# A change to a kernel

A Trainium2 kernel in Tile for eight cores. Each change is traced through the code before it is run; then its result is given, and at the end why.

## The inputs

From the reference program:

~~~python
kernel_name = 'mk_recurrent_d1_jaxref_r4_25e84b'
~~~

The reference program's inputs, by name, type and shape, before any split over the cores:

~~~text
L0_attn_hidden_states: bfloat16 [4, 512, 1024]
L0_attn_in_proj_w: bfloat16 [10304, 1024]
L0_attn_conv_weight: bfloat16 [6144, 4]
L0_attn_conv_bias: bfloat16 [6144]
L0_attn_dt_bias: bfloat16 [64]
L0_attn_A_log: bfloat16 [64]
L0_attn_D: bfloat16 [64]
L0_attn_norm_weight: bfloat16 [4096]
L0_attn_out_proj_w: bfloat16 [1024, 4096]
L0_ffn_W_res: bfloat16 [16, 1024]
L0_ffn_W_pre: bfloat16 [4, 1024]
L0_ffn_W_post: bfloat16 [4, 1024]
L0_ffn_H_res_base: bfloat16 [4, 4]
L0_ffn_H_pre_base: bfloat16 [4]
L0_ffn_H_post_base: bfloat16 [4]
L0_ffn_gate: bfloat16 [1]
L0_ffn_W_branch: bfloat16 [256, 256]
~~~

## The kernel

This version passes the check below. Parts that the changes do not touch are left out, as marked.

~~~python
import concourse.bass as bass
from concourse import mybir
from concourse.kernels.custom_comms.mesh import (
    tile_mesh_allgather_device,
    tile_mesh_alltoall_device,
)
BF = mybir.dt.bfloat16
F16 = mybir.dt.float16
F32 = mybir.dt.float32
AF = mybir.ActivationFunctionType
ALU = mybir.AluOpType
AX = mybir.AxisListType
GROUPS = [list(range(8))]
NB = 4
NC = 4
NT = NB * NC
def input_shard_spec():
    return {}
def kernel(tc, ins, outs):
    nc = tc.nc
    x_d = ins["L0_attn_hidden_states"][:, :, :].flatten_outer_dims()
    win = ins["L0_attn_in_proj_w"]
    cw = ins["L0_attn_conv_weight"]
    cb = ins["L0_attn_conv_bias"]
    dtb = ins["L0_attn_dt_bias"]
    alog = ins["L0_attn_A_log"]
    dD = ins["L0_attn_D"]
    nw_d = ins["L0_attn_norm_weight"]
    wo_d = ins["L0_attn_out_proj_w"]
    wres, wpre, wpost = ins["L0_ffn_W_res"], ins["L0_ffn_W_pre"], ins["L0_ffn_W_post"]
    hres, hpre, hpost = ins["L0_ffn_H_res_base"], ins["L0_ffn_H_pre_base"], ins["L0_ffn_H_post_base"]
    gate_d, wb_d = ins["L0_ffn_gate"], ins["L0_ffn_W_branch"]
    out = outs[0][:, :, :].flatten_outer_dims()
    pid = nc.partition_id()
    ch = pid // 2
    dh = pid % 2
    ds = bass.ds
    from contextlib import ExitStack
    es = ExitStack()
    with es, nc.allow_low_precision(reason="bf16 matmul operands"), nc.allow_non_contiguous_dma(reason="small parameter loads"):
        cp = es.enter_context(tc.sbuf_pool(name="const", bufs=1))
# ... lines 42 to 45 left out
        xr = ep.tile([128, NT, 1024], BF, name="xr")
        xTs = [cp.tile([128, 8, 512], BF, name=f"xT{b}") for b in range(NB)]
        wzT = cp.tile([128, 8, 512], BF, name="wzT")
        wxT = cp.tile([128, 8, 768], BF, name="wxT")
        w32T = cp.tile([128, 8, 32], BF, name="w32T")
        r2 = cp.tile([128, 4], F32, name="r2")
        mhalf = cp.tile([128, 4], F32, name="mhalf")
        nc.vector.memset(mhalf[:], -0.5)
        def bcast(ap_1d, n):
            return ap_1d.unsqueeze(0).to_broadcast([128, n])
        def load_w(dst, row0, n):
            for j in range(n):
                nc.sync.dma_start_transpose(out=dst[:, :, j * 128:(j + 1) * 128], in_=win[ds(row0 + j * 128, 128), :])
        rsa = cp.tile([128, NT], F32, name="rsa")
        mva = cp.tile([128, NT, 2], F32, name="mva")
        ves = {}
        def ln_stats(tt):
            src = xr[:, tt, :]
            st = wk.tile([128, 2, 6], F32, name="st", bufs=4)
            for i in range(2):
                nc.vector.bn_stats(out=st[:, i, :], in_=src[:, i * 512:(i + 1) * 512])
            mv, rs = mva[:, tt, :], rsa[:, tt:tt + 1]
            nc.vector.bn_aggr(out=mv, in_=st[:].rearrange("p a b -> p (a b)"))
            ve = wk.tile([128, 1], F32, name="ve", bufs=4)
            nc.vector.tensor_scalar(ve[:], mv[:, 1:2], 1e-5, None, ALU.add)
            nc.gpsimd.tensor_tensor(rs, ve[:], mhalf[:, 0:1], ALU.pow)
        def ln_apply(tt):
            src, mv, rs = xr[:, tt, :], mva[:, tt, :], rsa[:, tt:tt + 1]
            nb = wk.tile([128, 1], F32, name="nb", bufs=4)
            nc.vector.scalar_tensor_tensor(nb[:], mv[:, 0:1], -1.0, rs, ALU.mult, ALU.mult)
            nc.scalar.activation(src, src, AF.Identity, bias=nb[:], scale=rs)
        def ln_trans(tt):
            tp = ps.tile([128, 8, 128], BF, name="sp", bufs=2)
            for k in range(8):
                nc.tensor.transpose(tp[:, k, :], xr[:, tt, k * 128:(k + 1) * 128], ident[:])
            for eng, k0 in ((nc.vector.tensor_copy, 0), (nc.scalar.copy, 4)):
                eng(xTs[0][:, k0:k0 + 4, tt * 128:(tt + 1) * 128], tp[:, k0:k0 + 4, :])
        def ln_tile(tt):
            ln_stats(tt)
            ln_apply(tt)
            nc.sync.dma_start_transpose(out=xTs[tt // 4][:, :, tt % 4 * 128:(tt % 4 + 1) * 128], in_=xr[:, tt, :])
        hxs, szs = {}, {}
        def silu2(dst, p, scale):
            th = wk.tile([128, 512], F32, name="th", bufs=2)
            nc.scalar.activation(th[:], p, AF.Tanh, scale=scale)
            nc.vector.scalar_tensor_tensor(dst, th[:], 1.0, p, ALU.add, ALU.mult)
        def proj_z(b):
            sz = wk.tile([128, 4, 512], BF, name="sz", bufs=3)
            szs[b] = sz
            for c in range(4):
                p = ps.tile([128, 512], F32, name="mm", bufs=2)
                for k in range(8):
                    nc.tensor.matmul(p[:], lhsT=xTs[b][:, k, c * 128:c * 128 + 128], rhs=wzT[:, k, :], start=(k == 0), stop=(k == 7))
                silu2(sz[:, c, :], p[:], 0.5)
                yield
        def proj_x(b):
            hx = wk.tile([128, 6, 515], BF, name="hx", bufs=3)
            hxs[b] = hx
            nc.gpsimd.memset(hx[:, :, 0:3], 0.0)
            for a in (4, 5, 0, 1, 2, 3):
                p = ps.tile([128, 512], F32, name="mm", bufs=2)
                for k in range(8):
                    nc.tensor.matmul(p[:], lhsT=wxT[:, k, a * 128:(a + 1) * 128], rhs=xTs[b][:, k, :], start=(k == 0), stop=(k == 7))
                nc.scalar.copy(hx[:, a, 3:515], p[:])
                yield
        w32 = ep.tile([32, 1024], BF, name="w32")
        identf = cp.tile([128, 128], F32, name="identf")
        ident = cp.tile([128, 128], BF, name="ident")
        base_b = cp.tile([128, 24], BF, name="base_b")
        order = es.enter_context(ExitStack())
        order.enter_context(tc.manual_schedule(engines={mybir.EngineType.PE, mybir.EngineType.SP}))
        with tc.manual_schedule():
            for tt in range(4):
                nc.scalar.dma_start(out=xr[:, tt, :], in_=x_d[tt * 128:(tt + 1) * 128, :])
            load_w(wzT[:], pid * 512, 4)
            nc.gpsimd.memset(identf[:], 0.0)
            nc.gpsimd.affine_select(out=identf[:], in_=identf[:], compare_op=ALU.not_equal, fill=1.0, base=0, pattern=[[-1, 128]], channel_multiplier=1)
            nc.vector.tensor_copy(ident[:], identf[:])
            nc.gpsimd.dma_start(out=w32[24:32, :], in_=win[ds(10240 + pid * 8, 8), :])
            nc.gpsimd.dma_start(out=w32[0:8, :], in_=wres[ds(dh * 8, 8), :])
            nc.gpsimd.dma_start(out=w32[8:16, :], in_=wres[ds(8 - dh * 8, 8), :])
            nc.gpsimd.dma_start(out=w32[16:20, :], in_=wpre[:, :])
            nc.gpsimd.dma_start(out=w32[20:22, :], in_=wpost[ds(dh * 2, 2), :])
            nc.gpsimd.dma_start(out=w32[22:24, :], in_=wpost[ds(2 - dh * 2, 2), :])
            cwt = cp.tile([128, 6, 4], BF, name="cwt")
            nc.scalar.dma_start(out=cwt[:, 4, :], in_=cw[ds(4096 + pid * 128, 128), :])
            nc.scalar.dma_start(out=cwt[:, 5, :], in_=cw[ds(5120 + pid * 128, 128), :])
            cb_bc = cp.tile([128, 2], BF, name="cb_bc")
            nc.scalar.dma_start(out=cb_bc[:, 0:1], in_=cb[ds(4096 + pid * 128, 128)].unsqueeze(1))
            nc.scalar.dma_start(out=cb_bc[:, 1:2], in_=cb[ds(5120 + pid * 128, 128)].unsqueeze(1))
            nc.scalar.dma_start(out=cwt[:, 0:4, :], in_=cw[ds(pid * 512, 512), :].rearrange("(a p) k -> p a k", p=128))
            cb_row = cp.tile([1, 512], BF, name="cb_row")
            nc.scalar.dma_start(out=cb_row[:], in_=cb[ds(pid * 512, 512)].unsqueeze(0))
            dtb_b = cp.tile([128, 8], BF, name="dtb_b")
            nc.scalar.dma_start(out=dtb_b[:], in_=bcast(dtb[ds(pid * 8, 8)], 8))
            alog_b = cp.tile([128, 8], BF, name="alog_b")
            nc.scalar.dma_start(out=alog_b[:], in_=bcast(alog[ds(pid * 8, 8)], 8))
            dD_b = cp.tile([128, 8], BF, name="dD_b")
            nc.scalar.dma_start(out=dD_b[:], in_=bcast(dD[ds(pid * 8, 8)], 8))
            gate_b = cp.tile([128, 1], BF, name="gate_b")
            nc.scalar.dma_start(out=gate_b[:], in_=bcast(gate_d[:], 1))
            nw_c = cp.tile([128, 4], BF, name="nw_c")
            nc.scalar.dma_start(out=nw_c[:], in_=nw_d[ds(pid * 512, 512)].rearrange("(a p) -> p a", p=128))
            wb = cp.tile([128, 2, 256], BF, name="wb")
            nc.scalar.dma_start(out=wb[:], in_=wb_d[:, :].rearrange("(a p) c -> p a c", p=128))
            zg = proj_z(0)
            ln_stats(0)
            ln_stats(1)
            ln_apply(0)
            ln_trans(0)
            ln_stats(2)
            ln_apply(1)
            next(zg)
            ln_trans(1)
            ln_stats(3)
            ln_apply(2)
            next(zg)
            ln_trans(2)
            ln_apply(3)
            next(zg)
            ln_trans(3)
            for tt in range(4, 8):
                nc.sync.dma_start(out=xr[:, tt, :], in_=x_d[tt * 128:(tt + 1) * 128, :])
            load_w(wxT[:, :, 512:640], 8192 + pid * 128, 1)
            load_w(wxT[:, :, 640:768], 9216 + pid * 128, 1)
            load_w(wxT[:, :, 0:256], 4096 + pid * 512, 2)
            for tt in range(8, 12):
                nc.sync.dma_start(out=xr[:, tt, :], in_=x_d[tt * 128:(tt + 1) * 128, :])
            load_w(wxT[:, :, 256:512], 4096 + pid * 512 + 256, 2)
            for tt in range(12, NT):
                nc.sync.dma_start(out=xr[:, tt, :], in_=x_d[tt * 128:(tt + 1) * 128, :])
            nc.sync.dma_start_transpose(out=w32T[:], in_=w32[:])
            nc.gpsimd.dma_start(out=base_b[:, 0:8], in_=bcast(hres[ds(dh * 2, 2), :].flatten(), 8))
            nc.gpsimd.dma_start(out=base_b[:, 8:16], in_=bcast(hres[ds(2 - dh * 2, 2), :].flatten(), 8))
            nc.gpsimd.dma_start(out=base_b[:, 16:20], in_=bcast(hpre[:], 4))
            nc.gpsimd.dma_start(out=base_b[:, 20:22], in_=bcast(hpost[ds(dh * 2, 2)], 2))
            nc.gpsimd.dma_start(out=base_b[:, 22:24], in_=bcast(hpost[ds(2 - dh * 2, 2)], 2))
            next(zg)
        xnos = {}
        onesf = cp.tile([128, 128], F32, name="onesf")
        nc.vector.memset(onesf[:], 1.0)
        upperf = cp.tile([128, 128], F32, name="upperf")
        nc.gpsimd.affine_select(out=upperf[:], in_=onesf[:], compare_op=ALU.is_ge, fill=0.0, base=0, pattern=[[1, 128]], channel_multiplier=-1)
        ones1 = cp.tile([1, 128], BF, name="ones1")
        nc.vector.memset(ones1[:], 1.0)
        cwh = cp.tile([128, 24], BF, name="cwh")
        nc.vector.tensor_scalar(cwh[:], cwt[:].rearrange("p a k -> p (a k)"), 0.5, None, ALU.mult)
        cdiag = cp.tile([128, 6, 4, 128], BF, name="cdiag")
        identb = lambda n: ident[:].unsqueeze(1).to_broadcast([128, n, 128])
        for lo, hi, eng in ((16, 24, nc.vector), (0, 4, nc.gpsimd), (4, 8, nc.gpsimd), (8, 12, nc.gpsimd), (12, 16, nc.gpsimd)):
            eng.tensor_tensor(cdiag[:].rearrange("p a k c -> p (a k) c")[:, lo:hi, :], identb(hi - lo), cwh[:, lo:hi].unsqueeze(2).to_broadcast([128, hi - lo, 128]), ALU.mult)
        cbh = cp.tile([1, 512], BF, name="cbh")
        nc.vector.tensor_scalar(cbh[:], cb_row[:], 0.5, None, ALU.mult)
        cbf = cp.tile([128, 2], F32, name="cbf")
        nc.vector.tensor_scalar(cbf[:], cb_bc[:], 0.5, None, ALU.mult)
        ddiag = cp.tile([128, 8, 128], BF, name="ddiag")
        nc.gpsimd.tensor_tensor(ddiag[:], identb(8), dD_b[:].unsqueeze(2).to_broadcast([128, 8, 128]), ALU.mult)
        nwf = cp.tile([128, 4], F32, name="nwf")
        nc.vector.tensor_scalar(nwf[:], nw_c[:], 0.5, None, ALU.mult)
        dmask = cp.tile([128, 8], F32, name="dmask")
        nc.vector.tensor_reduce(dmask[:], identf[:].rearrange("p (q h) -> p h q", h=8), AX.X, ALU.add)
        cmask = cp.tile([128, 2], F32, name="cmask")
        nc.vector.tensor_reduce(cmask[:], identf[:].rearrange("p (g c h) -> p c g h", g=8, c=2), AX.XY, ALU.add)
        gsel = cp.tile([128, 8], F32, name="gsel")
        nc.vector.tensor_reduce(gsel[:], identf[:].rearrange("p (g e) -> p g e", g=8), AX.X, ALU.add)
        glo = cp.tile([128, 2], F32, name="glo")
        nc.vector.tensor_tensor(glo[:, 0:1], gsel[:, 0:1], gsel[:, 1:2], ALU.add)
        nc.vector.scalar_tensor_tensor(glo[:, 1:2], gsel[:, 2:3], -1.0, gsel[:, 3:4], ALU.mult, ALU.subtract)
        dm16 = cp.tile([64, 8, 128], F16, name="dm16")
        nc.vector.tensor_copy(dm16[:], dmask[0:64, :].unsqueeze(2).to_broadcast([64, 8, 128]))
        lE = cp.tile([128, NT, 128], F16, name="lE")
        nc.gpsimd.memset(lE[:, 0, :], 0.0)
        nc.gpsimd.affine_select(out=lE[:, 0, :], in_=lE[:, 0, :], compare_op=ALU.not_equal, fill=1.0, base=-64, pattern=[[-1, 64], [0, 2]], channel_multiplier=1)
        nc.vector.tensor_copy(lE[64:128, 1:NT, :], lE[64:128, 0, :].unsqueeze(1).to_broadcast([64, NT - 1, 128]))
        rEs = []
        em = cp.tile([128, 128], F16, name="em")
        nc.gpsimd.memset(em[:], 0.0)
        nc.gpsimd.affine_select(out=em[:], in_=em[:], compare_op=ALU.is_ge, fill=-60000.0, base=64, pattern=[[1, 64], [0, 2]], channel_multiplier=-1)
        for i in range(2):
            rE = cp.tile([128, 8, 128], F16, name=f"rE{i}")
            nc.vector.tensor_copy(rE[64:128], em[64:128, :].unsqueeze(1).to_broadcast([64, 8, 128]))
            rEs.append(rE)
        ecum = cp.tile([128, NT, 8], F32, name="ecum")
        dec = cp.tile([128, NT, 8], F32, name="dec")
        wvb = cp.tile([128, NT, 8], BF, name="wvb")
        V = cp.tile([64, 8, 128], F16, name="V")
        lgts = []
        def decays():
            dtp = ps.tile([128, NT, 32], F32, name="aux", bufs=1)
            for tt in range(NT):
                for k in range(8):
                    nc.tensor.matmul(dtp[:, tt, :], lhsT=xTs[tt // 4][:, k, tt % 4 * 128:(tt % 4 + 1) * 128], rhs=w32T[:, k, :], start=(k == 0), stop=(k == 7))
            yield
            lgt = cp.tile([128, NT, 24], F32, name="lgt")
            nc.vector.tensor_copy(lgt[:], dtp[:, :, 0:24])
            lgts.append(lgt)
            dtx = ep.tile([128, NT, 8], F32, name="dtx")
            nc.vector.tensor_tensor(dtx[:], dtp[:, :, 24:32], dtb_b[:].unsqueeze(1).to_broadcast([128, NT, 8]), ALU.add)
            dtv = ep.tile([128, NT, 8], F32, name="dtv")
            nc.scalar.activation(dtv[:], dtx[:], AF.Softplus)
            lnd = ep.tile([128, NT, 8], F32, name="lnd")
            nc.vector.tensor_scalar(lnd[:], dtv[:], 1e-19, None, ALU.max)
            nc.scalar.activation(lnd[:], lnd[:], AF.Ln)
            nc.vector.tensor_tensor(lnd[:], lnd[:], dtx[:], ALU.min)
            negA = cp.tile([128, 8], F32, name="negA")
            nc.scalar.activation(negA[:], alog_b[:], AF.Exp)
            av = ep.tile([128, NT, 8], F32, name="av")
            nc.vector.scalar_tensor_tensor(av[:], dtv[:], -1.0, negA[:].unsqueeze(1).to_broadcast([128, NT, 8]), ALU.mult, ALU.mult)
            nc.vector.tensor_scalar(av[:], av[:], -70.0, None, ALU.max)
            avf = av[:].rearrange("p t h -> p (t h)")
            lndf = lnd[:].rearrange("p t h -> p (t h)")
            a4 = wk.tile([128, 8, 4, 16], F32, name="y", bufs=2)
            nc.vector.tensor_copy(a4[:], av[:].rearrange("p (q c) h -> p q (c h)", c=2).unsqueeze(2).to_broadcast([128, 8, 4, 16]))
            l4 = wk.tile([128, 8, 4, 16], F32, name="S", bufs=2)
            nc.gpsimd.memset(l4[:], 0.0)
            nc.vector.tensor_scalar(l4[:, :, 2:4, :], lnd[:].rearrange("p (q c) h -> p q (c h)", c=2).unsqueeze(2).to_broadcast([128, 8, 2, 16]), -1.0, None, ALU.mult)
            for half in range(2):
                yield
                c4 = ps.tile([64, 4, 128], F32, name=("aux", "yd")[half], bufs=1)
                for j in range(4):
                    q = half * 4 + j
                    nc.tensor.matmul(c4[:, j, :], lhsT=a4[:, q, :, :].rearrange("p g e -> p (g e)"), rhs=upperf[:], start=True, stop=False)
                    nc.tensor.matmul(c4[:, j, :], lhsT=l4[:, q, :, :].rearrange("p g e -> p (g e)"), rhs=identf[:], start=False, stop=True)
                hi = wk.tile([64, 4, 128], F16, name="xs", bufs=2)
                nc.vector.tensor_copy(hi[:], c4[:])
                lo = wk.tile([64, 4, 128], F16, name="xw", bufs=2)
                nc.vector.tensor_tensor(lo[:], c4[:], hi[:], ALU.subtract)
                tv = wk.tile([64, 4, 128], F16, name="yn", bufs=2)
                nc.vector.tensor_scalar(tv[:], lo[:], gsel[0:64, 1:2], glo[0:64, 1:2], ALU.mult, ALU.add)
                nc.vector.scalar_tensor_tensor(V[:, half * 4:half * 4 + 4, :], hi[:], gsel[0:64, 0:1], tv[:], ALU.mult, ALU.add)
                nc.vector.tensor_scalar(tv[:], lo[:], gsel[0:64, 3:4], glo[0:64, 0:1], ALU.mult, ALU.add)
                nc.vector.scalar_tensor_tensor(tv[:], hi[:], gsel[0:64, 2:3], tv[:], ALU.mult, ALU.add)
                for c2 in range(2):
                    nc.vector.tensor_scalar(lE[0:64, half * 8:half * 8 + 8, :].rearrange("p (q c) s -> p q c s", c=2)[:, :, c2, :], tv[:], cmask[0:64, c2:c2 + 1], None, ALU.mult)
            yield
            cum = ps.tile([128, 128], F32, name="yo", bufs=1)
            nc.tensor.matmul(cum[:], lhsT=upperf[:], rhs=avf, start=True, stop=True)
            cums = ep.tile([128, 128], F32, name="cums")
            nc.vector.tensor_copy(cums[:], cum[:])
            nc.scalar.activation(ecum[:].rearrange("p t h -> p (t h)"), cums[:], AF.Exp)
            yield
            tot = ps.tile([128, 128], F32, name="xc", bufs=1)
            nc.tensor.matmul(tot[:], lhsT=onesf[:], rhs=avf, start=True, stop=True)
            nc.scalar.activation(dec[:].rearrange("p t h -> p (t h)"), tot[:], AF.Exp)
            wv = ep.tile([128, NT, 8], F32, name="wv")
            wvf = wv[:].rearrange("p t h -> p (t h)")
            nc.vector.tensor_tensor(wvf, tot[:], cums[:], ALU.subtract)
            nc.vector.tensor_tensor(wvf, wvf, lndf, ALU.add)
            nc.scalar.activation(wvb[:].rearrange("p t h -> p (t h)"), wvf, AF.Exp)
        bcs, gms, btoks, sends, recvs = {}, {}, {}, {}, {}
        def bc_conv(b):
            hx = hxs[b]
            bcT = []
            for a in (4, 5):
                p = ps.tile([128, 512], F32, name="mm", bufs=2)
                for k in range(4):
                    nc.tensor.matmul(p[:], lhsT=cdiag[:, a, k, :], rhs=hx[:, a, k:k + 512], start=(k == 0), stop=(k == 3))
                th = wk.tile([128, 512], F32, name="th", bufs=2)
                nc.scalar.activation(th[:], p[:], AF.Tanh, bias=cbf[:, a - 4:a - 3])
                nc.gpsimd.tensor_scalar(th[:], th[:], 1.0, None, ALU.add)
                t = wk.tile([128, 512], BF, name=f"bc{a}")
# ... lines 307 to 309 left out
        def bc_scores(b):
            BT, CT = bcs[b]
            gp = ps.tile([128, 4, 128], F32, name="yo", bufs=1)
            for c in range(4):
                nc.tensor.matmul(gp[:, c, :], lhsT=BT[:, c * 128:(c + 1) * 128], rhs=CT[:, c * 128:(c + 1) * 128], start=True, stop=True)
            gm = wk.tile([128, 4, 128], BF, name="gm")
            nc.vector.tensor_tensor(gm[:], gp[:], upperf[:].unsqueeze(1).to_broadcast([128, 4, 128]), ALU.mult)
            gms[b] = gm
        def bc_tok(b):
            BT, CT = bcs[b]
            bt = ps.tile([128, 4, 128], BF, name="aux", bufs=1)
            for c in range(3):
                nc.tensor.transpose(bt[:, c, :], BT[:, c * 128:(c + 1) * 128], ident[:])
            btok = wk.tile([128, 3, 128], BF, name="btok")
            nc.scalar.copy(btok[:], bt[:, 0:3, :])
            btoks[b] = btok
        xss, Es, yns, Ss, Sbs, xws = {}, {}, {}, {}, {}, {}
        def p1(t):
# ... lines 328 to 333 left out
            E = wk.tile([128, 8, 128], BF, name="E", bufs=2)
            for hf in range(2):
                sp = ps.tile([128, 512], F32, name="sp", bufs=2)
# ... lines 337 to 339 left out
            xc = ps.tile([128, 512], F32, name="xc", bufs=1)
# ... lines 341 to 344 left out
            xs = wk.tile([128, 512], BF, name="xs", bufs=2)
            silu2(xs[:], xc[:], 1.0)
            xss[t] = xs
            if c < 3:
                xw = wk.tile([128, 512], BF, name="xw", bufs=2)
                nc.gpsimd.tensor_tensor(xw[:].rearrange("p (h q) -> p h q", h=8), xs[:].rearrange("p (h q) -> p h q", h=8), wvb[:, t, :].unsqueeze(2).to_broadcast([128, 8, 64]), ALU.mult)
                xws[t] = xw
        def pm(t):
            E = Es[t]
            nc.vector.tensor_tensor(E[:], E[:], gms[t // 4][:, t % 4, :].unsqueeze(1).to_broadcast([128, 8, 128]), ALU.mult)
        def p2(t):
            b, c = t // 4, t % 4
            BT, CT = bcs[b]
            E, xs = Es[t], xss[t]
            y = wk.tile([128, 512], F32, name="y", bufs=2)
            if c > 0:
                yo = ps.tile([128, 512], F32, name="yo", bufs=1)
                nc.tensor.matmul(yo[:], lhsT=CT[:, c * 128:(c + 1) * 128], rhs=Sbs[t - 1][:], start=True, stop=True)
                nc.vector.tensor_tensor(y[:].rearrange("p (h q) -> p h q", h=8), yo[:].rearrange("p (h q) -> p h q", h=8), ecum[:, t, :].unsqueeze(2).to_broadcast([128, 8, 64]), ALU.mult)
            yd = ps.tile([128, 512], F32, name="yd", bufs=1)
# ... lines 365 to 371 left out
            sq = wk.tile([128, 512], BF, name="sq", bufs=1)
            ss = wk.tile([128, 1], F32, name="ss", bufs=4)
            nc.scalar.activation(sq[:], y[:], AF.Square, accum_out=ss[:])
            rs = wk.tile([128, 1], F32, name="rsg", bufs=4)
            nc.gpsimd.tensor_scalar(rs[:], ss[:], 1.0 / 512, 1e-5, ALU.mult, ALU.add)
            nc.gpsimd.tensor_tensor(rs[:], rs[:], mhalf[:, 0:1], ALU.pow)
            yn = wk.tile([128, 512], BF, name="yn", bufs=2)
            nc.vector.scalar_tensor_tensor(yn[:], y[:], rs[:], szs[b][:, c, :], ALU.mult, ALU.mult)
            yns[t] = yn
        def p2s(t):
# ... lines 382 to 384 left out
            dS = ps.tile([128, 512], F32, name="yo", bufs=1)
            nc.tensor.matmul(dS[:], lhsT=btoks[b][:, c, :], rhs=xws[t][:], start=True, stop=True)
            Sn = wk.tile([128, 512], F32, name="S", bufs=2)
            if c == 0:
                nc.scalar.copy(Sn[:], dS[:])
            else:
                Sd = wk.tile([128, 512], F32, name="Sd", bufs=1)
# ... lines 392 to 394 left out
            Sb = wk.tile([128, 512], BF, name="Sb", bufs=2)
            nc.gpsimd.tensor_copy(Sb[:], Sn[:])
            Sbs[t] = Sb
        def p3(t):
            b, c = t // 4, t % 4
            if c == 0:
                sends[b] = late.tile([128, 8, 4, 128], BF, name="send", bufs=1)
            send, yn = sends[b], yns[t]
            tp = ps.tile([128, 4, 128], BF, name="aux", bufs=1)
# ... lines 404 to 408 left out
            if c == 3:
                recv = cp.tile([128, 8, 512], BF, name=f"xT{b}")
# ... lines 411 to 413 left out
        Pg = cp.tile([128, 4, 2, 4], BF, name="Pg")
        pq = cp.tile([128, 4, 2, 4], BF, name="pq")
        idg = cp.tile([128, 128], BF, name="idg")
        def ffn_mix():
            gs = cp.tile([128, 1], F32, name="gs")
# ... lines 419 to 421 left out
            g1 = cp.tile([128, 1], F32, name="g1")
            nc.vector.tensor_scalar(g1[:], gs[:], -1.0, 1.0, ALU.mult, ALU.add)
            nc.vector.tensor_scalar(idg[:], ident[:], g1[:], None, ALU.mult)
            L = cp.tile([128, 4, 24], F32, name="L")
            for b in range(NB):
                xn = cp.tile([128, 1024], BF, name=f"xno{b}")
# ... lines 428 to 430 left out
            r2a = cp.tile([128, NT], F32, name="r2a")
# ... lines 432 to 439 left out
            pp = cp.tile([128, 4, 2, 4], F32, name="pp")
            pv = L[:, :, 16:24].rearrange("p b (w n) -> p b w n", w=2)
            mx = cp.tile([128, 4, 2], F32, name="mx")
# ... lines 443 to 445 left out
            sm = cp.tile([128, 4, 2], F32, name="sm")
# ... lines 447 to 451 left out
            Z = cp.tile([128, 4, 4, 4], F32, name="Z")
            zs = [128, 4, 4, 4]
            nc.vector.tensor_scalar(Z[:], L[:, :, 0:16].rearrange("p b (i j) -> p b i j", i=4), 10.0, None, ALU.mult)
            m4 = cp.tile([128, 4, 4], F32, name="m4")
            s4 = cp.tile([128, 4, 4], F32, name="s4")
            P = cp.tile([128, 4, 4, 4], F32, name="P")
# ... lines 458 to 480 left out
        def ffn_out(b):
            xn = xnos[b]
            xp = ps.tile([128, 2, 2, 128], F32, name="mm", bufs=2)
            dgp = cp.tile([128, 2, 4, 128], BF, name="dgp", bufs=1)
# ... lines 485 to 490 left out
            dgm = cp.tile([128, 2, 4, 128], BF, name="dg", bufs=1)
            nc.vector.tensor_tensor(dgm[:].rearrange("p i n t -> p (i n) t"), identb(8), Pg[:, b, :, :].rearrange("p i n -> p (i n)").unsqueeze(2).to_broadcast([128, 8, 128]), ALU.mult)
            xpT = cp.tile([128, 2, 2, 128], BF, name="xpT", bufs=1)
            nc.scalar.copy(xpT[:], xp[:])
            gp = ps.tile([128, 512], F32, name="mm", bufs=2)
            for i in range(2):
                o = gp[:, i * 256:(i + 1) * 256]
                for n in range(4):
                    nc.tensor.matmul(o, lhsT=dgm[:, i, n, :], rhs=xn[:, n * 256:(n + 1) * 256], start=(n == 0), stop=False)
                nc.tensor.matmul(o, lhsT=idg[:], rhs=xn[:, ds(dh * 512 + i * 256, 256)], start=False, stop=False)
                for a in range(2):
                    nc.tensor.matmul(o, lhsT=xpT[:, i, a, :], rhs=wb[:, a, :], start=False, stop=(a == 1))
            sg = cp.tile([128, 512], BF, name="sg", bufs=2)
            silu2(sg[:], gp[:], 0.5)
            sgs[b] = sg
            yield
        def load_wo():
            woT = late.tile([128, 32, 512], BF, name="woT")
            for j in range(4):
                nc.sync.dma_start_transpose(out=woT[:, :, j * 128:(j + 1) * 128], in_=wo_d[ds(dh * 512 + j * 128, 128), :])
            return woT
        outs_sb = {}
        def out_proj(b, keep):
            p = ps.tile([128, 512], F32, name="mm", bufs=2)
            recv = recvs[b]
            for kk in range(32):
                g, a = kk // 4, kk % 4
                nc.tensor.matmul(p[:], lhsT=recv[:, g, a * 128:(a + 1) * 128], rhs=woT[:, kk, :], start=(kk == 0), stop=(kk == 31))
                if kk % 8 == 7 and kk < 31:
                    yield
            if keep is None:
                outs_sb[b] = p[:]
                final(b)
            else:
                nc.scalar.copy(keep, p[:])
                outs_sb[b] = keep
            yield
        def final(b):
            xo = late.tile([128, 512], BF, name="xol", bufs=1)
            nc.gpsimd.dma_start(out=xo[:], in_=x_d[ds(ch * 128 + b * 512, 128), ds(dh * 512, 512)])
            t = wk.tile([128, 512], F32, name="th", bufs=2)
            nc.vector.scalar_tensor_tensor(t[:], outs_sb[b], 0.5, sgs[b][:], ALU.mult, ALU.mult)
            res = late.tile([128, 512], BF, name="res", bufs=1)
            nc.vector.tensor_tensor(res[:], t[:], xo[:], ALU.add)
            gat = cp.tile([128, 8, 512], BF, name=f"xT{b % 3}")
            tile_mesh_allgather_device(tc, gat[:], res[:], "R p f -> S p R f", replica_groups=GROUPS)
            nc.sync.dma_start(
                out=out[b * 512:(b + 1) * 512, :].rearrange("(c p) (h f) -> p c h f", p=128, h=2),
                in_=gat[:].rearrange("p (c h) f -> p c h f", h=2),
            )
        def late_work():
            ob = wk.tile([128, 3, 512], F32, name="hx", bufs=3)
            yield from out_proj(0, ob[:, 0, :])
            yield from out_proj(1, ob[:, 1, :])
            yield from ffn_out(0)
            final(0)
            yield from ffn_out(1)
            final(1)
            yield from ffn_out(2)
            yield from ffn_out(3)
            yield from out_proj(2, None)
        from itertools import chain
        def step(g, n=1):
            for _ in range(n):
                if next(g, "end") == "end":
                    return
        def drain(g):
            for _ in g:
                pass
        tail = iter(range(4, NT))
        for _ in proj_x(0):
            for tt in (next(tail, None), next(tail, None)):
                if tt is not None:
                    ln_tile(tt)
        fill = chain(proj_x(1), proj_z(1), proj_x(2), proj_z(2), proj_x(3), proj_z(3), late_work())
        dg_ = decays()
        mix = ffn_mix()
        step(dg_)
        step(fill, 3)
        step(mix)
        for _ in dg_:
            step(fill)
            step(mix)
        early_stack.close()
        late = es.enter_context(tc.sbuf_pool(name="late", bufs=1, reuse_waits="tile"))
        woT = load_wo()
        step(mix, 10)
        step(fill)
        bc_conv(0)
        p1(0)
        step(fill)
        bc_scores(0)
        bc_tok(0)
        pm(0)
        counts = [2, 2, 2, 2] + [2, 2, 2, 2] + [2, 2, 2, 3] + [3, 3, 3, 2]
        for t in range(NT):
            b, c = t // 4, t % 4
            n = counts[t]
            if c == 3 and b < 3:
                bc_conv(b + 1)
            if t < NT - 1:
                p1(t + 1)
            step(fill)
            n -= 1
            p2(t)
            if n > 0:
                step(fill)
                n -= 1
            p2s(t)
            if c == 3 and b < 3:
                bc_scores(b + 1)
            if t < NT - 1:
                pm(t + 1)
            if t > 0:
                p3(t - 1)
            step(fill, n)
            if c == 3 and b < 3:
                bc_tok(b + 1)
            step(mix, 10)
        step(fill)
        p3(NT - 1)
        drain(fill)
        drain(out_proj(3, None))
~~~

## The check

Each version is built for the chip and then run in the instruction-level simulator with its race detector on. The run must end, and the outputs must be finite and agree with the reference within bounds. A version can fail by a data race, a semaphore race, a deadlock, NaN or inf, wrong values, a read of memory that it has not written, or a refusal by the build. The simulator fills memory that was never written with NaN and refuses most reads of bytes that still belong to an earlier tile. Tile gives a tile its slot at its first write; tiles of one tag take their slots in the order in which the code first writes them, while other ready work may be reordered; a deadlock over slots is found when the kernel is built.

## Change 1, to the kernel above

~~~diff
--- before.py
+++ after.py
@@ -80,22 +80,22 @@
                 nc.tensor.transpose(tp[:, k, :], xr[:, tt, k * 128:(k + 1) * 128], ident[:])
             for eng, k0 in ((nc.vector.tensor_copy, 0), (nc.scalar.copy, 4)):
                 eng(xTs[0][:, k0:k0 + 4, tt * 128:(tt + 1) * 128], tp[:, k0:k0 + 4, :])
-        def ln_tile(tt):
-            ln_stats(tt)
-            ln_apply(tt)
+        def ln_out(tt):
             nc.sync.dma_start_transpose(out=xTs[tt // 4][:, :, tt % 4 * 128:(tt % 4 + 1) * 128], in_=xr[:, tt, :])
         hxs, szs = {}, {}
         def silu2(dst, p, scale):
             th = wk.tile([128, 512], F32, name="th", bufs=2)
             nc.scalar.activation(th[:], p, AF.Tanh, scale=scale)
             nc.vector.scalar_tensor_tensor(dst, th[:], 1.0, p, ALU.add, ALU.mult)
-        def proj_z(b):
+        def proj_z(b, split=False):
             sz = wk.tile([128, 4, 512], BF, name="sz", bufs=3)
             szs[b] = sz
             for c in range(4):
                 p = ps.tile([128, 512], F32, name="mm", bufs=2)
                 for k in range(8):
                     nc.tensor.matmul(p[:], lhsT=xTs[b][:, k, c * 128:c * 128 + 128], rhs=wzT[:, k, :], start=(k == 0), stop=(k == 7))
+                if split:
+                    yield
                 silu2(sz[:, c, :], p[:], 0.5)
                 yield
         def proj_x(b):
@@ -112,119 +112,179 @@
         identf = cp.tile([128, 128], F32, name="identf")
         ident = cp.tile([128, 128], BF, name="ident")
         base_b = cp.tile([128, 24], BF, name="base_b")
+        cwt = cp.tile([128, 6, 4], BF, name="cwt")
+        cb_bc = cp.tile([128, 2], BF, name="cb_bc")
+        cb_row = cp.tile([1, 512], BF, name="cb_row")
+        dtb_b = cp.tile([128, 8], BF, name="dtb_b")
+        alog_b = cp.tile([128, 8], BF, name="alog_b")
+        dD_b = cp.tile([128, 8], BF, name="dD_b")
+        gate_b = cp.tile([128, 1], BF, name="gate_b")
+        nw_c = cp.tile([128, 4], BF, name="nw_c")
+        wb = cp.tile([128, 2, 256], BF, name="wb")
+        onesf = cp.tile([128, 128], F32, name="onesf")
+        upperf = cp.tile([128, 128], F32, name="upperf")
+        ones1 = cp.tile([1, 128], BF, name="ones1")
+        cwh = cp.tile([128, 24], BF, name="cwh")
+        cdiag = cp.tile([128, 6, 4, 128], BF, name="cdiag")
+        cbh = cp.tile([1, 512], BF, name="cbh")
+        cbf = cp.tile([128, 2], F32, name="cbf")
+        ddiag = cp.tile([128, 8, 128], BF, name="ddiag")
+        nwf = cp.tile([128, 4], F32, name="nwf")
+        dmask = cp.tile([128, 8], F32, name="dmask")
+        cmask = cp.tile([128, 2], F32, name="cmask")
+        gsel = cp.tile([128, 8], F32, name="gsel")
+        glo = cp.tile([128, 2], F32, name="glo")
+        dm16 = cp.tile([64, 8, 128], F16, name="dm16")
+        lE = cp.tile([128, NT, 128], F16, name="lE")
+        em = cp.tile([128, 128], F16, name="em")
+        rEs = [cp.tile([128, 8, 128], F16, name=f"rE{i}") for i in range(2)]
+        identb = lambda n: ident[:].unsqueeze(1).to_broadcast([128, n, 128])
+        xnos = {}
+        def cdiag_part(eng, lo, hi):
+            eng.tensor_tensor(cdiag[:].rearrange("p a k c -> p (a k) c")[:, lo:hi, :], identb(hi - lo), cwh[:, lo:hi].unsqueeze(2).to_broadcast([128, hi - lo, 128]), ALU.mult)
+        def small_loads():
+            nc.gpsimd.dma_start(out=cwt[:, 4, :], in_=cw[ds(4096 + pid * 128, 128), :])
+            yield
+            nc.gpsimd.dma_start(out=cwt[:, 5, :], in_=cw[ds(5120 + pid * 128, 128), :])
+            yield
+            nc.gpsimd.dma_start(out=cb_bc[:, 0:1], in_=cb[ds(4096 + pid * 128, 128)].unsqueeze(1))
+            yield
+            nc.gpsimd.dma_start(out=cb_bc[:, 1:2], in_=cb[ds(5120 + pid * 128, 128)].unsqueeze(1))
+            yield
+            nc.gpsimd.dma_start(out=cwt[:, 0:4, :], in_=cw[ds(pid * 512, 512), :].rearrange("(a p) k -> p a k", p=128))
+            yield
+            nc.gpsimd.dma_start(out=cb_row[:], in_=cb[ds(pid * 512, 512)].unsqueeze(0))
+            yield
+            nc.gpsimd.dma_start(out=dtb_b[:], in_=bcast(dtb[ds(pid * 8, 8)], 8))
+            yield
+            nc.gpsimd.dma_start(out=alog_b[:], in_=bcast(alog[ds(pid * 8, 8)], 8))
+            yield
+            nc.gpsimd.dma_start(out=base_b[:, 0:8], in_=bcast(hres[ds(dh * 2, 2), :].flatten(), 8))
+            yield
+            nc.gpsimd.dma_start(out=base_b[:, 8:16], in_=bcast(hres[ds(2 - dh * 2, 2), :].flatten(), 8))
+            yield
+            nc.gpsimd.dma_start(out=base_b[:, 16:20], in_=bcast(hpre[:], 4))
+            yield
+            nc.gpsimd.dma_start(out=base_b[:, 20:22], in_=bcast(hpost[ds(dh * 2, 2)], 2))
+            yield
+            nc.gpsimd.dma_start(out=base_b[:, 22:24], in_=bcast(hpost[ds(2 - dh * 2, 2)], 2))
+            yield
+            nc.gpsimd.dma_start(out=dD_b[:], in_=bcast(dD[ds(pid * 8, 8)], 8))
+            yield
+            nc.gpsimd.dma_start(out=gate_b[:], in_=bcast(gate_d[:], 1))
+            yield
+            nc.gpsimd.dma_start(out=nw_c[:], in_=nw_d[ds(pid * 512, 512)].rearrange("(a p) -> p a", p=128))
+            yield
+            nc.gpsimd.dma_start(out=wb[:], in_=wb_d[:, :].rearrange("(a p) c -> p a c", p=128))
+            yield
+        def pool_consts():
+            for a in range(4):
+                cdiag_part(nc.gpsimd, a * 4, a * 4 + 4)
+                yield
+            for h in range(0, 8, 4):
+                nc.gpsimd.tensor_tensor(ddiag[:, h:h + 4, :], identb(4), dD_b[:, h:h + 4].unsqueeze(2).to_broadcast([128, 4, 128]), ALU.mult)
+                yield
+            for h in range(0, 8, 4):
+                nc.gpsimd.tensor_copy(dm16[:, h:h + 4, :], dmask[0:64, h:h + 4].unsqueeze(2).to_broadcast([64, 4, 128]))
+                yield
+            for q in range(1, NT, 3):
+                nc.gpsimd.tensor_copy(lE[64:128, q:q + 3, :], lE[64:128, 0, :].unsqueeze(1).to_broadcast([64, 3, 128]))
+                yield
+            for rE in rEs:
+                for h in range(0, 8, 4):
+                    nc.gpsimd.tensor_copy(rE[64:128, h:h + 4, :], em[64:128, :].unsqueeze(1).to_broadcast([64, 4, 128]))
+                    yield
         order = es.enter_context(ExitStack())
         order.enter_context(tc.manual_schedule(engines={mybir.EngineType.PE, mybir.EngineType.SP}))
         with tc.manual_schedule():
             for tt in range(4):
                 nc.scalar.dma_start(out=xr[:, tt, :], in_=x_d[tt * 128:(tt + 1) * 128, :])
             load_w(wzT[:], pid * 512, 4)
+            for tt in range(4, 8):
+                nc.sync.dma_start(out=xr[:, tt, :], in_=x_d[tt * 128:(tt + 1) * 128, :])
+            load_w(wxT[:, :, 512:640], 8192 + pid * 128, 1)
+            load_w(wxT[:, :, 640:768], 9216 + pid * 128, 1)
+            load_w(wxT[:, :, 0:128], 4096 + pid * 512, 1)
+            for tt in range(8, 12):
+                nc.sync.dma_start(out=xr[:, tt, :], in_=x_d[tt * 128:(tt + 1) * 128, :])
+            load_w(wxT[:, :, 128:512], 4096 + pid * 512 + 128, 3)
+            for tt in range(12, NT):
+                nc.sync.dma_start(out=xr[:, tt, :], in_=x_d[tt * 128:(tt + 1) * 128, :])
+            nc.vector.memset(onesf[:], 1.0)
+            nc.vector.memset(ones1[:], 1.0)
             nc.gpsimd.memset(identf[:], 0.0)
             nc.gpsimd.affine_select(out=identf[:], in_=identf[:], compare_op=ALU.not_equal, fill=1.0, base=0, pattern=[[-1, 128]], channel_multiplier=1)
-            nc.vector.tensor_copy(ident[:], identf[:])
+            nc.gpsimd.affine_select(out=upperf[:], in_=onesf[:], compare_op=ALU.is_ge, fill=0.0, base=0, pattern=[[1, 128]], channel_multiplier=-1)
             nc.gpsimd.dma_start(out=w32[24:32, :], in_=win[ds(10240 + pid * 8, 8), :])
             nc.gpsimd.dma_start(out=w32[0:8, :], in_=wres[ds(dh * 8, 8), :])
             nc.gpsimd.dma_start(out=w32[8:16, :], in_=wres[ds(8 - dh * 8, 8), :])
             nc.gpsimd.dma_start(out=w32[16:20, :], in_=wpre[:, :])
             nc.gpsimd.dma_start(out=w32[20:22, :], in_=wpost[ds(dh * 2, 2), :])
             nc.gpsimd.dma_start(out=w32[22:24, :], in_=wpost[ds(2 - dh * 2, 2), :])
-            cwt = cp.tile([128, 6, 4], BF, name="cwt")
-            nc.scalar.dma_start(out=cwt[:, 4, :], in_=cw[ds(4096 + pid * 128, 128), :])
-            nc.scalar.dma_start(out=cwt[:, 5, :], in_=cw[ds(5120 + pid * 128, 128), :])
-            cb_bc = cp.tile([128, 2], BF, name="cb_bc")
-            nc.scalar.dma_start(out=cb_bc[:, 0:1], in_=cb[ds(4096 + pid * 128, 128)].unsqueeze(1))
-            nc.scalar.dma_start(out=cb_bc[:, 1:2], in_=cb[ds(5120 + pid * 128, 128)].unsqueeze(1))
-            nc.scalar.dma_start(out=cwt[:, 0:4, :], in_=cw[ds(pid * 512, 512), :].rearrange("(a p) k -> p a k", p=128))
-            cb_row = cp.tile([1, 512], BF, name="cb_row")
-            nc.scalar.dma_start(out=cb_row[:], in_=cb[ds(pid * 512, 512)].unsqueeze(0))
-            dtb_b = cp.tile([128, 8], BF, name="dtb_b")
-            nc.scalar.dma_start(out=dtb_b[:], in_=bcast(dtb[ds(pid * 8, 8)], 8))
-            alog_b = cp.tile([128, 8], BF, name="alog_b")
-            nc.scalar.dma_start(out=alog_b[:], in_=bcast(alog[ds(pid * 8, 8)], 8))
-            dD_b = cp.tile([128, 8], BF, name="dD_b")
-            nc.scalar.dma_start(out=dD_b[:], in_=bcast(dD[ds(pid * 8, 8)], 8))
-            gate_b = cp.tile([128, 1], BF, name="gate_b")
-            nc.scalar.dma_start(out=gate_b[:], in_=bcast(gate_d[:], 1))
-            nw_c = cp.tile([128, 4], BF, name="nw_c")
-            nc.scalar.dma_start(out=nw_c[:], in_=nw_d[ds(pid * 512, 512)].rearrange("(a p) -> p a", p=128))
-            wb = cp.tile([128, 2, 256], BF, name="wb")
-            nc.scalar.dma_start(out=wb[:], in_=wb_d[:, :].rearrange("(a p) c -> p a c", p=128))
-            zg = proj_z(0)
+            nc.sync.dma_start_transpose(out=w32T[:], in_=w32[:])
+            nc.vector.tensor_copy(ident[:], identf[:])
+            nc.vector.tensor_reduce(dmask[:], identf[:].rearrange("p (q h) -> p h q", h=8), AX.X, ALU.add)
+            nc.vector.tensor_reduce(cmask[:], identf[:].rearrange("p (g c h) -> p c g h", g=8, c=2), AX.XY, ALU.add)
+            nc.vector.tensor_reduce(gsel[:], identf[:].rearrange("p (g e) -> p g e", g=8), AX.X, ALU.add)
+            nc.vector.tensor_tensor(glo[:, 0:1], gsel[:, 0:1], gsel[:, 1:2], ALU.add)
+            nc.vector.scalar_tensor_tensor(glo[:, 1:2], gsel[:, 2:3], -1.0, gsel[:, 3:4], ALU.mult, ALU.subtract)
+            loads, consts, zg = small_loads(), pool_consts(), proj_z(0, True)
+            def one(g):
+                return next(g, "end") != "end"
             ln_stats(0)
             ln_stats(1)
+            one(loads)
             ln_apply(0)
+            ln_stats(2)
+            one(loads)
+            ln_apply(1)
             ln_trans(0)
-            ln_stats(2)
-            ln_apply(1)
-            next(zg)
+            ln_stats(3)
+            one(loads)
+            ln_apply(2)
             ln_trans(1)
-            ln_stats(3)
-            ln_apply(2)
-            next(zg)
+            one(zg)
+            ln_apply(3)
             ln_trans(2)
-            ln_apply(3)
-            next(zg)
             ln_trans(3)
+            nc.gpsimd.memset(em[:], 0.0)
+            nc.gpsimd.affine_select(out=em[:], in_=em[:], compare_op=ALU.is_ge, fill=-60000.0, base=64, pattern=[[1, 64], [0, 2]], channel_multiplier=-1)
+            nc.gpsimd.memset(lE[:, 0, :], 0.0)
+            nc.gpsimd.affine_select(out=lE[:, 0, :], in_=lE[:, 0, :], compare_op=ALU.not_equal, fill=1.0, base=-64, pattern=[[-1, 64], [0, 2]], channel_multiplier=1)
             for tt in range(4, 8):
-                nc.sync.dma_start(out=xr[:, tt, :], in_=x_d[tt * 128:(tt + 1) * 128, :])
-            load_w(wxT[:, :, 512:640], 8192 + pid * 128, 1)
-            load_w(wxT[:, :, 640:768], 9216 + pid * 128, 1)
-            load_w(wxT[:, :, 0:256], 4096 + pid * 512, 2)
-            for tt in range(8, 12):
-                nc.sync.dma_start(out=xr[:, tt, :], in_=x_d[tt * 128:(tt + 1) * 128, :])
-            load_w(wxT[:, :, 256:512], 4096 + pid * 512 + 256, 2)
-            for tt in range(12, NT):
-                nc.sync.dma_start(out=xr[:, tt, :], in_=x_d[tt * 128:(tt + 1) * 128, :])
-            nc.sync.dma_start_transpose(out=w32T[:], in_=w32[:])
-            nc.gpsimd.dma_start(out=base_b[:, 0:8], in_=bcast(hres[ds(dh * 2, 2), :].flatten(), 8))
-            nc.gpsimd.dma_start(out=base_b[:, 8:16], in_=bcast(hres[ds(2 - dh * 2, 2), :].flatten(), 8))
-            nc.gpsimd.dma_start(out=base_b[:, 16:20], in_=bcast(hpre[:], 4))
-            nc.gpsimd.dma_start(out=base_b[:, 20:22], in_=bcast(hpost[ds(dh * 2, 2)], 2))
-            nc.gpsimd.dma_start(out=base_b[:, 22:24], in_=bcast(hpost[ds(2 - dh * 2, 2)], 2))
-            next(zg)
-        xnos = {}
-        onesf = cp.tile([128, 128], F32, name="onesf")
-        nc.vector.memset(onesf[:], 1.0)
-        upperf = cp.tile([128, 128], F32, name="upperf")
-        nc.gpsimd.affine_select(out=upperf[:], in_=onesf[:], compare_op=ALU.is_ge, fill=0.0, base=0, pattern=[[1, 128]], channel_multiplier=-1)
-        ones1 = cp.tile([1, 128], BF, name="ones1")
-        nc.vector.memset(ones1[:], 1.0)
-        cwh = cp.tile([128, 24], BF, name="cwh")
-        nc.vector.tensor_scalar(cwh[:], cwt[:].rearrange("p a k -> p (a k)"), 0.5, None, ALU.mult)
-        cdiag = cp.tile([128, 6, 4, 128], BF, name="cdiag")
-        identb = lambda n: ident[:].unsqueeze(1).to_broadcast([128, n, 128])
-        for lo, hi, eng in ((16, 24, nc.vector), (0, 4, nc.gpsimd), (4, 8, nc.gpsimd), (8, 12, nc.gpsimd), (12, 16, nc.gpsimd)):
-            eng.tensor_tensor(cdiag[:].rearrange("p a k c -> p (a k) c")[:, lo:hi, :], identb(hi - lo), cwh[:, lo:hi].unsqueeze(2).to_broadcast([128, hi - lo, 128]), ALU.mult)
-        cbh = cp.tile([1, 512], BF, name="cbh")
-        nc.vector.tensor_scalar(cbh[:], cb_row[:], 0.5, None, ALU.mult)
-        cbf = cp.tile([128, 2], F32, name="cbf")
-        nc.vector.tensor_scalar(cbf[:], cb_bc[:], 0.5, None, ALU.mult)
-        ddiag = cp.tile([128, 8, 128], BF, name="ddiag")
-        nc.gpsimd.tensor_tensor(ddiag[:], identb(8), dD_b[:].unsqueeze(2).to_broadcast([128, 8, 128]), ALU.mult)
-        nwf = cp.tile([128, 4], F32, name="nwf")
-        nc.vector.tensor_scalar(nwf[:], nw_c[:], 0.5, None, ALU.mult)
-        dmask = cp.tile([128, 8], F32, name="dmask")
-        nc.vector.tensor_reduce(dmask[:], identf[:].rearrange("p (q h) -> p h q", h=8), AX.X, ALU.add)
-        cmask = cp.tile([128, 2], F32, name="cmask")
-        nc.vector.tensor_reduce(cmask[:], identf[:].rearrange("p (g c h) -> p c g h", g=8, c=2), AX.XY, ALU.add)
-        gsel = cp.tile([128, 8], F32, name="gsel")
-        nc.vector.tensor_reduce(gsel[:], identf[:].rearrange("p (g e) -> p g e", g=8), AX.X, ALU.add)
-        glo = cp.tile([128, 2], F32, name="glo")
-        nc.vector.tensor_tensor(glo[:, 0:1], gsel[:, 0:1], gsel[:, 1:2], ALU.add)
-        nc.vector.scalar_tensor_tensor(glo[:, 1:2], gsel[:, 2:3], -1.0, gsel[:, 3:4], ALU.mult, ALU.subtract)
-        dm16 = cp.tile([64, 8, 128], F16, name="dm16")
-        nc.vector.tensor_copy(dm16[:], dmask[0:64, :].unsqueeze(2).to_broadcast([64, 8, 128]))
-        lE = cp.tile([128, NT, 128], F16, name="lE")
-        nc.gpsimd.memset(lE[:, 0, :], 0.0)
-        nc.gpsimd.affine_select(out=lE[:, 0, :], in_=lE[:, 0, :], compare_op=ALU.not_equal, fill=1.0, base=-64, pattern=[[-1, 64], [0, 2]], channel_multiplier=1)
-        nc.vector.tensor_copy(lE[64:128, 1:NT, :], lE[64:128, 0, :].unsqueeze(1).to_broadcast([64, NT - 1, 128]))
-        rEs = []
-        em = cp.tile([128, 128], F16, name="em")
-        nc.gpsimd.memset(em[:], 0.0)
-        nc.gpsimd.affine_select(out=em[:], in_=em[:], compare_op=ALU.is_ge, fill=-60000.0, base=64, pattern=[[1, 64], [0, 2]], channel_multiplier=-1)
-        for i in range(2):
-            rE = cp.tile([128, 8, 128], F16, name=f"rE{i}")
-            nc.vector.tensor_copy(rE[64:128], em[64:128, :].unsqueeze(1).to_broadcast([64, 8, 128]))
-            rEs.append(rE)
+                ln_stats(tt)
+                one(loads)
+                one(loads)
+                one(zg)
+                if tt > 4:
+                    ln_apply(tt - 1)
+                one(zg)
+            ln_apply(7)
+            for tt in range(4, 8):
+                ln_out(tt)
+            xg = proj_x(0)
+            for tt in range(8, NT):
+                ln_stats(tt)
+                one(loads)
+                one(loads)
+                if tt == 9:
+                    nc.vector.tensor_scalar(cwh[:], cwt[:].rearrange("p a k -> p (a k)"), 0.5, None, ALU.mult)
+                    cdiag_part(nc.vector, 16, 24)
+                    nc.vector.tensor_scalar(cbh[:], cb_row[:], 0.5, None, ALU.mult)
+                    nc.vector.tensor_scalar(cbf[:], cb_bc[:], 0.5, None, ALU.mult)
+                if tt > 9:
+                    one(consts)
+                one(xg)
+                if tt > 8:
+                    ln_apply(tt - 1)
+                    ln_out(tt - 1)
+            ln_apply(NT - 1)
+            ln_out(NT - 1)
+            nc.vector.tensor_scalar(nwf[:], nw_c[:], 0.5, None, ALU.mult)
+            while one(xg):
+                pass
+        while one(consts):
+            pass
         ecum = cp.tile([128, NT, 8], F32, name="ecum")
         dec = cp.tile([128, NT, 8], F32, name="dec")
         wvb = cp.tile([128, NT, 8], BF, name="wvb")
@@ -557,11 +617,6 @@
         def drain(g):
             for _ in g:
                 pass
-        tail = iter(range(4, NT))
-        for _ in proj_x(0):
-            for tt in (next(tail, None), next(tail, None)):
-                if tt is not None:
-                    ln_tile(tt)
         fill = chain(proj_x(1), proj_z(1), proj_x(2), proj_z(2), proj_x(3), proj_z(3), late_work())
         dg_ = decays()
         mix = ffn_mix()
~~~

### Trace

1. The diff, hunk by hunk.
 - `ln_tile` becomes `ln_out(tt)`, which keeps only the SP transpose of `xr[:, tt, :]` into `xTs`.
 - `proj_z` gains `split`, an extra `yield` between matmul and `silu2` (PSUM tag "mm").
 - The constants' `cp.tile` calls, `identb` and `xnos` move up; generators `small_loads` and `pool_consts` are added.
 - In the manual block, the `xr` 4..15 and `wxT` loads move forward on SP; the small loads go from the scalar queue to gpsimd; masks, `ln_stats`, `ln_apply`, `proj_z(0)` and `proj_x(0)` are interleaved anew.
 - `dm16`, `lE[64:128, 1:]`, `rE` and `ddiag` are built on gpsimd in pieces.
 - The old `tail` loop around `proj_x(0)` goes.

2. Do the weight loads still fill `wxT`? The slices are 512:640 from row 8192 + pid·128, 640:768 from 9216 + pid·128, 0:128 from 4096 + pid·512, and 128:512 from 4096 + pid·512 + 128 with n = 3. The last covers j = 0, 1, 2 into columns 128, 256, 384. Together they cover columns 0 to 767, and the row offsets match the former 0:256 and 256:512 loads. `xr` rows 4..7, 8..11 and 12..15 are each loaded once.

3. Does SP, in written order, stop on something later? Its order is `wzT`, the `xr` and `wxT` loads, `w32T`, then the `ln_out` calls. The first groups write fresh memory. `w32T` waits for the six gpsimd DMAs into `w32`, written just above it; rows 0:8, 8:16, 16:20, 20:22, 22:24 and 24:32 are all there. Those DMAs wait on nothing from SP. The Pool work ahead of them is the `identf` memset and select, and `upperf` from `onesf`, whose vector memset is written earlier. No cycle arises.
 All transposes shown are still issued from SP, so the Trainium skill's DMA page warning about transposes in flight on two different streams is not touched.

4. Generator counts for `loads`. The yields are cwt 4, cwt 5, two `cb_bc`, cwt 0:4, `cb_row`, `dtb_b`, `alog_b`, five `base_b`, `dD_b`, `gate_b`, `nw_c`, `wb`: 17.
 Calls: 3 in the head, then 2 in each of tt = 4..7, giving 11. After tt = 8 there are 13, after tt = 9 there are 15, and tt = 10 brings 17. Later calls return "end" harmlessly.
 Is `cwh` formed too early? It sits in `if tt == 9`, after calls 14 and 15; cwt is complete at call 5, `cb_bc` at 4, `cb_row` at 6. `nwf` is after the loop; `nw_c` is call 16. All five `base_b` pieces cover 0:24 by call 13. Every reader follows its DMA in the trace, so Tile sees a read after a write and adds the wait for the DMA's completion.

5. `consts`. From tt = 10 to 15 there are six calls: four `cdiag_part` on rows 0:4, 4:8, 8:12, 12:16, then both halves of `ddiag`. `cwh` was written at tt = 9 and `dD_b` at load 14, also within tt = 9. The vector part fills rows 16:24, so `cdiag` has all 24 rows.
 The loop after the block drains the rest: `dm16` halves 0:4 and 4:8; `lE` with q = 1, 4, 7, 10, 13, the last covering 13:16, so rows 1..15; each `rE` in two halves on partitions 64:128. Could this run before its sources exist in the trace? `dmask`, `em` and `lE[:, 0, :]` are all written within the manual block, before the final drain. The reads of `rE` and `lE` rows 0:64 belong to other writers: `decays` writes `lE[0:64]`, later in the trace and so ordered after the memset of `lE[:, 0, :]`.

6. Are the moved operations legal on gpsimd? Each reads and writes SBUF only: `dm16` copies F32 to F16, `lE` and `rE` copy F16, `ddiag` and `cdiag` multiply BF operands. None touches PSUM, which gpsimd cannot reach. Source and destination partitions are equal (0:64 or 64:128). The GPSIMD page of the Trainium skill warns that consecutive Pool instructions are no barrier between cores; here each partition's result depends on the same partition only, and Tile's dependencies stand as well. The small DMAs need no transpose, so the SWDGE path fits; dtypes are BF on the tile side as in the former calls, and queue choice changes nothing in the access pattern. The largest counts of short runs are 512 (`cwt[:, 0:4]`, `nw_c`). No space grows: the same tiles are declared once each.

7. `zg` with `split=True`: 8 yields. Call 1 (after `ln_trans(1)`) issues matmul c = 0, which reads `xTs[0]` columns 0:128, written by `ln_trans(0)`. At tt = 4 the calls give silu c0, then matmul c1; tt = 5 silu c1, matmul c2; tt = 6 silu c2, matmul c3; tt = 7 silu c3, then the end. `ln_trans(3)` precedes the loop, so c = 2 and 3 read filled columns. `szs[0]` gets all four chunks. Chained `proj_z(1..3)` keep `split=False`.
 Does "mm" with 2 buffers block? Each p is read by its tanh and vector step before the next matmul is written, so a third tile waits only on earlier code.

8. `xg`: six yields, called at tt = 8..15, so it ends on the seventh call; the final `while` exits at once. The first call writes `hx` by gpsimd memset then the a = 4 chunk, needing `wxT` 512:640 and all of `xTs[0]`. Both are written before. `hxs[0]` exists before `bc_conv(0)`.

9. Layer norm for every tile. `ln_stats` runs for 0..15. `ln_apply`: 0, 1, 2, 3 in the head; 4, 5, 6 at tt = 5, 6, 7; 7 after the loop; 8..14 at tt = 9..15; 15 after. `ln_out` for 4..7 follows `ln_apply(7)`, and 8..15 each follow their own apply. So `xTs[1..3]` are full before `decays` and `proj_x(1)`. Each `ln_apply` follows its `ln_stats`, so `rs` and `mv` are written.
 Could "st", "ve" (4 slots) or "nb" (4) stick under the manual order? Stats run at most two tiles ahead, and `st` and `ve` are finished with inside `ln_stats`. "sp" has 2 slots for four transposes; `ln_trans(2)` waits for the copies of `ln_trans(0)`, written earlier on DVE and ACT. No wait points forward.

10. Names. `ident` is copied on vector before `ln_trans`; `cmask`, `gsel` and `glo` are computed in order from `identf`. `one` and `consts` remain visible after the `with`. `tail` and `ln_tile` have no printed reader left. The left-out lines of `bc_conv`, `ffn_mix`, `ffn_out` and others consume constants under unchanged names.

11. Weighing. No wait on a later instruction, unwritten read, or lost chunk was found. The riskiest new access is the `cwh` read of `cwt` at tt = 9; it closes because the fifth load is issued in the tt = 4 trip. The second is `ddiag` reading `dD_b`, closed by load 14 at tt = 9 ahead of the first `ddiag` call at tt = 14. The forecast is that the version passes; the residue is some rule of the builder that the printed lines do not show.

Verdict before the run: it passes the check (chance of passing: 88 in 100).

### Result

The version passed the check.

## Why change 1 passed

A near version read memory that it had not written, or went out of bounds:

~~~text
concourse.bass_interp.WorkerFailure: Worker process crashed during simulation: 1 (exit code 1), 2 (exit code 1), 3 (exit code 1), 4 (exit code 1), 5 (exit code 1), 6 (exit code 1), 7 (exit code 1), 8 (exit code 1)
Worker 1 raised RuntimeError: Attempt to read data for sbuf tensor w32_126 (id: 18) accessed memory that's uninitialized
(The other workers' errors are in this exception's `raised`, and on stderr.)
~~~

From that version to this one:

~~~diff
--- before.py
+++ after.py
@@ -211,5 +211,4 @@
             for tt in range(12, NT):
                 nc.sync.dma_start(out=xr[:, tt, :], in_=x_d[tt * 128:(tt + 1) * 128, :])
-            nc.sync.dma_start_transpose(out=w32T[:], in_=w32[:])
             nc.vector.memset(onesf[:], 1.0)
             nc.vector.memset(ones1[:], 1.0)
@@ -223,4 +222,5 @@
             nc.gpsimd.dma_start(out=w32[20:22, :], in_=wpost[ds(dh * 2, 2), :])
             nc.gpsimd.dma_start(out=w32[22:24, :], in_=wpost[ds(2 - dh * 2, 2), :])
+            nc.sync.dma_start_transpose(out=w32T[:], in_=w32[:])
             nc.vector.tensor_copy(ident[:], identf[:])
             nc.vector.tensor_reduce(dmask[:], identf[:].rearrange("p (q h) -> p h q", h=8), AX.X, ALU.add)
~~~

It holds because `nc.sync.dma_start_transpose(out=w32T[:], in_=w32[:])` stands after all six `nc.gpsimd.dma_start(out=w32[...])` loads. Their rows 0:8, 8:16, 16:20, 20:22, 22:24 and 24:32 cover the whole 32-row tile. Tile derives dependencies from accesses in the order the code makes them, so the transpose becomes a read after six writes and waits for their completion, although SP issues it and Pool issues the loads.

This was an easy place to break, because the change gathers the SP loads at the front and leaves the `w32` loads behind the Pool mask work.

The near version had the transpose directly after the `xr` loads for `range(12, NT)`, ahead of every `w32` load. At that point no writer existed to wait for, so nothing made the read follow the loads. Its message, a read of sbuf tensor `w32_126` that was "uninitialized", gives no instruction, but the reader is the transpose: it is the only printed reader of `w32`, and moving that line alone removed the fault. The two versions differ only in its position.

The other moved reads hold the same way: `cwt` is complete at the fifth load, in the `tt = 4` trip, before `cwh` at `tt == 9`; `dD_b` is load 14, before `ddiag` starts at `tt = 14`.

The trace in hindsight. The forecast was right. Step 3 decided it: it lists the six `w32` loads with their rows and notes they are "written just above" the transpose. Step 11 ranked `cwt` and `dD_b` as riskiest instead; the near run points to `w32`.

Step 6: "(0:64 or 64:128)" is false for `cdiag_part` and `ddiag`, which span 0:128. Its "depends on the same partition only" does not close the Pool hazard: `em` is selected from start 0 and copied into `rE` from start 64, so partition 64 belongs to core 4, then core 0. Tile's tracked dependency must close it; not run on a chip. The `lE` copies are alike.

Steps 4, 5, 7, 8 and 9 recount correctly. Step 10 leaned on left-out readers; the pass settles them in the simulator.

To carry over. When loads and transposes are regrouped by queue in Tile code, check that each moved read, such as the `w32` transpose, still stands after every write that fills what it reads, since a read written first gets no wait on them.
